# A change to a kernel

A Trainium2 kernel in Tile. Each change is traced through the code before it is run; then its result is given, and at the end why.

## The inputs

The reference program's inputs, by name, type and shape:

~~~text
L0_attn_hidden_states: float32 [8, 256, 128]
L0_attn_Wq: float32 [256, 128]
L0_attn_Wk: float32 [256, 128]
L0_attn_Wv: float32 [1024, 128]
L0_attn_Wo: float32 [128, 1024]
L0_attn_g_weight: float32 [64]
L0_ffn_gate_w: float32 [2, 128]
L0_ffn_w1: float32 [2, 128, 512]
L0_ffn_b1: float32 [2, 512]
L0_ffn_w2: float32 [2, 512, 128]
L0_ffn_b2: float32 [2, 128]
L0_ffn_sw1: float32 [128, 512]
L0_ffn_sb1: float32 [512]
L0_ffn_sw2: float32 [512, 128]
L0_ffn_sb2: float32 [128]
L1_attn_W_qkv: float32 [128, 384]
L1_attn_W_o: float32 [128, 128]
L1_ffn_Wg: float32 [8, 128]
L1_ffn_W1: float32 [8, 256, 128]
L1_ffn_W2: float32 [8, 256, 128]
L1_ffn_W3: float32 [8, 128, 256]
~~~

## The kernel

This version passes the check below. Parts that the changes do not touch are left out, as marked.

~~~python
import math
from contextlib import ExitStack
import numpy as np
import concourse.bass as bass
import concourse.tile as tile
from concourse import mybir
from concourse.masks import make_identity
from concourse._compat import with_exitstack
F32 = mybir.dt.float32
BF16 = mybir.dt.bfloat16
I32 = mybir.dt.int32
AF = mybir.ActivationFunctionType
ALU = mybir.AluOpType
AX = mybir.AxisListType
P = 128
B, T, D = 8, 256, 128
NT = B * T // P
TG = 4
NG = NT // TG
GW = TG * P
NH = 16
FD = 16
HD = 64
DH = 8
HID = 512
E, F = 8, 256
NFC = E * F // P
SN = 2 * TG + E - 1
SW = D + 2
SC = 3 * P
NEG = -1e30
LN_EPS = 1e-5
RMS_EPS = 1e-5
HEADS = [8 * f + 2 * i + j for f in range(2) for j in range(2) for i in range(4)]
S_GW, S_WG, S_B1, S_G, S_M2, S_END = 0, 2, 10, 22, 23, 25
C_COS, C_SIN, C_M2, C_M4, C_TRI, C_TWO, C_SEL, C_ONE, C_LOW, C_FULL, C_TILE, C_DEST, C_END = 0, 256, 512, 514, 518, 582, 614, 742, 746, 748, 752, 767, 775
# ... lines 37 to 83 left out
):
    nc = tc.nc
    early = ExitStack()
    dram = ctx.enter_context(tc.tile_pool(name="dram", bufs=1, space=bass.MemoryType.DRAM))
    cpool = ctx.enter_context(tc.tile_pool(name="const", bufs=1))
    xpool = ctx.enter_context(tc.tile_pool(name="x", bufs=6))
    gpool = ctx.enter_context(tc.tile_pool(name="group", bufs=2))
    hpool = ctx.enter_context(tc.tile_pool(name="hidden", bufs=4))
    spool = ctx.enter_context(tc.tile_pool(name="stat", bufs=4))
    first = ExitStack()
    w0pool = first.enter_context(tc.tile_pool(name="first", bufs=1, side="right"))
    layer0 = ExitStack()
    wpool = layer0.enter_context(tc.tile_pool(name="work", bufs=3))
    lpool = layer0.enter_context(tc.tile_pool(name="layer0", bufs=2))
    ps_a = early.enter_context(tc.tile_pool(name="ps_a", bufs=2, space=bass.MemoryType.PSUM))
    ps_m = early.enter_context(tc.tile_pool(name="ps_m", bufs=2, space=bass.MemoryType.PSUM))
    def m_bank(name):
        return ps_m.tile([P, 512], F32, tag="m", name=name)
    turns = [m_bank, m_bank]
    def bank(name):
        f = turns.pop(0)
        turns.append(f)
        return f(name)
    def load(src, cols, name, eng, pool=cpool):
        t = pool.tile([src.shape[0], cols], F32, tag=name, name=name, bufs=1)
        eng.dma_start(t, src)
        return t
    def load_x(g):
        t = xpool.tile([P, TG, D], F32, tag="x", name=f"x0_{g}")
        nc.sync.dma_start(
            t, x[g * GW : (g + 1) * GW, :].rearrange("(t p) d -> p t d", p=P)
        )
        return t
    def load_xt(g):
        t = lpool.tile([P, GW], F32, tag="xt", name=f"xt_{g}", bufs=NG)
        nc.sync.dma_start(t, xt[:, g * GW : (g + 1) * GW])
        return t
    xts = {0: load_xt(0)}
    wqk_sb = load(wqk, 512, "wqk", nc.scalar, lpool)
    sml = load(small, S_END, "sml", nc.gpsimd)
    cst = load(consts, C_END, "cst", nc.gpsimd)
    wv_sb = load(wv, 1024, "wv", nc.scalar, lpool)
    wo_raw = hpool.tile([P, 8 * D], F32, tag="hid", name="wo_raw")
    nc.scalar.dma_start(wo_raw, wo)
    xs = {0: load_x(0)}
    for g in range(1, NG):
        xts[g] = load_xt(g)
        xs[g] = load_x(g)
    w1_sb = load(w1, 3 * HID, "w1", nc.sync, w0pool)
    w2_sb = load(w2, 3 * HID, "w2", nc.sync, w0pool)
    b2_sb = load(b2, D, "b2", nc.gpsimd)
    wqkv_sb = load(wqkv, 3 * D, "wqkv", nc.gpsimd)
    wsw_sb = load(wsw, 2 * D, "wsw", nc.gpsimd)
    wo1_sb = load(wo1, D, "wo1", nc.gpsimd)
    ident = cpool.tile([P, P], F32, tag="ident", name="ident")
    make_identity(nc, ident)
    ident_bf = cpool.tile([P, P], BF16, tag="ident_bf", name="ident_bf")
    nc.vector.tensor_copy(ident_bf, ident)
    def blocks(name, inside, outside, lower):
        t = wpool.tile([P, SC], F32, tag="at", name=name)
        nc.gpsimd.memset(t, inside)
        for c in (0, 256):
            nc.gpsimd.affine_select(
                out=t[:, c : c + P],
                in_=t[:, c : c + P],
                compare_op=ALU.is_ge,
                fill=outside,
                base=0,
                pattern=[[-1 if lower else 1, P]],
                channel_multiplier=1 if lower else -1,
            )
        return t
    causal = lpool.tile([P, 2 * P], F32, tag="causal", name="causal", bufs=1)
    c1 = blocks("c1", 1.0, 0.0, False)
    for a in range(2):
        nc.vector.tensor_copy(causal[:, a * P : (a + 1) * P], c1[:, 0:P])
    neg = blocks("neg", 0.0, NEG, True)
    mask = cpool.tile([P, 4 * P], BF16, tag="mask", name="mask")
    for j in range(4):
        nc.vector.tensor_copy(mask[:, j * P : (j + 1) * P], neg[:, 0:P])
    before = cpool.tile([P, P], BF16, tag="before", name="before")
    nc.gpsimd.memset(before, 1.0)
    nc.gpsimd.affine_select(
        out=before,
        in_=before,
        compare_op=ALU.is_ge,
        fill=0.0,
        base=-1,
        pattern=[[1, P]],
        channel_multiplier=-1,
    )
    ones_bf = cpool.tile([P, P], BF16, tag="ones_bf", name="ones_bf")
    nc.gpsimd.memset(ones_bf, 1.0)
    slots = [
        dram.tile([SN * P, SW if g == NG - 1 else D], F32, tag=f"slots{g}", name=f"slots{g}")
        for g in range(NG)
    ]
    answers = [
        dram.tile(
            [2 * GW if g == NG - 1 else SN * P, D], F32, tag=f"answers{g}", name=f"answers{g}"
        )
        for g in range(NG)
    ]
    empty = cpool.tile([P, SW], F32, tag="empty", name="empty")
    nc.gpsimd.memset(empty, 0.0)
    nc.gpsimd.memset(empty[:, D + 1 : D + 2], 1e6)
    def emptied():
        for t in slots:
            nc.sync.dma_start(
                t.rearrange("(t p) w -> p t w", p=P),
                empty[:, : t.shape[1]].unsqueeze(1).broadcast_to([P, SN, t.shape[1]]),
            )
    def column(name, value):
        t = cpool.tile([P, 1], F32, tag=name, name=name)
        nc.gpsimd.memset(t, value)
        return t
    eps_ln = column("eps_ln", LN_EPS)
    eps_rms = column("eps_rms", RMS_EPS)
    rt_half = column("rt_half", math.sqrt(0.5))
    wo_sb = lpool.tile([P, 8, D], F32, tag="wo", name="wo_sb", bufs=1)
# ... lines 204 to 206 left out
    ones3 = cpool.tile([3, 1], F32, tag="ones3", name="ones3")
    nc.gpsimd.memset(ones3, 1.0)
    b2col = cpool.tile([P, 1], F32, tag="b2col", name="b2col")
    gcol = cpool.tile([P, 1], F32, tag="gcol", name="gcol")
    gdiff = cpool.tile([P, P], F32, tag="gdiff", name="gdiff")
    def network_constants():
        pb = bank("pb")
        nc.tensor.matmul(pb[:, 0:1], b2_sb, ones3, start=True, stop=True)
        nc.vector.tensor_copy(b2col, pb[:, 0:1])
        nc.vector.tensor_sub(gcol, sml[:, S_GW : S_GW + 1], sml[:, S_GW + 1 : S_GW + 2])
        nc.vector.tensor_copy(gdiff, gcol.broadcast_to([P, P]))
    def transposed(src, name, eng, pbank=None, dst=None):
        pt = (pbank or bank)(f"pt_{name}")
        for t in range(TG):
            nc.tensor.transpose(pt[:, t * P : (t + 1) * P], src[:, t, :], ident)
        if dst is None:
            dst = gpool.tile([P, GW], F32, tag="xT", name=f"xT_{name}")
        if eng is nc.scalar:
            nc.scalar.copy(dst, pt)
        else:
            nc.vector.tensor_copy(dst, pt)
        return dst
    def layernorm(r, name, y=None):
        return scaled_rows(r, name, spreads(r, name), y)
    def spreads(r, name):
        n = r.shape[1]
        mv = spool.tile([P, n, 2], F32, tag="mv", name=f"mv_{name}")
        for t in range(n):
            st = spool.tile([P, 6], F32, tag="bn", name=f"bn_{name}_{t}")
            nc.vector.bn_stats(st, r[:, t, :])
            nc.vector.bn_aggr(mv[:, t, :], st)
        sd = spool.tile([P, n], F32, tag="sd", name=f"sd_{name}")
        nc.scalar.activation(sd, mv[:, :, 1], AF.Sqrt, bias=eps_ln)
        rs = spool.tile([P, n], F32, tag="rs", name=f"rs_{name}")
        nc.vector.reciprocal(rs, sd)
        return mv, rs
    def scaled_rows(r, name, spread, y=None):
        mv, rs = spread
        n = r.shape[1]
        if y is None:
            y = xpool.tile([P, n, D], F32, tag="x", name=f"x_{name}")
        for t in range(n):
            nc.vector.tensor_scalar(
                y[:, t, :],
                r[:, t, :],
                mv[:, t, 0:1],
                rs[:, t : t + 1],
                ALU.subtract,
                ALU.mult,
            )
        return y
    SQ_SCALE = 0.25 * math.sqrt(0.5)
    def attention0():
        two = cst[:, C_TWO : C_TWO + 32]
        sel = cst[:, C_SEL : C_SEL + P]
        xsum = spool.tile([P, B], F32, tag="xsum", name="xsum", bufs=1)
        vsum = spool.tile([P, 8, B], F32, tag="vsum", name="vsum", bufs=1)
        rsT = [
            lpool.tile([P, 512], F32, tag=f"rsT{i}", name=f"rsT{i}", bufs=1) for i in range(2)
# ... lines 266 to 269 left out
        def project(g):
            xT = xts[g]
            qTs[g] = lpool.tile([P, 2, GW], F32, tag="qT", name=f"qT_{g}")
            kTs[g] = gpool.tile([P, 4, GW], F32, tag="kT", name=f"kT_{g}")
            vs[g] = [
                hpool.tile([P, 2, NH * HD], F32, tag="hid", name=f"v_{g}_{s}") for s in range(2)
            ]
            def queries(f):
                pq = bank(f"pq_{g}_{f}")
                nc.tensor.matmul(
                    pq, wqk_sb[:, f * P : (f + 1) * P], xT, start=True, stop=True
                )
                nc.scalar.copy(qTs[g][:, f, :], pq)
            def keys(f):
                pk = bank(f"pk_{g}_{f}")
                nc.tensor.matmul(
                    pk, wqk_sb[:, (2 + f) * P : (3 + f) * P], xT, start=True, stop=True
                )
                for j in range(2):
                    nc.vector.tensor_scalar_mul(
                        kTs[g][:, 2 * f + j, :], pk, sml[:, S_M2 + j : S_M2 + j + 1]
                    )
            def values(t, hf):
                pv = bank(f"pv_{g}_{t}_{hf}")
                w = slice(hf * 512, (hf + 1) * 512)
                nc.tensor.matmul(
                    pv, xT[:, t * P : (t + 1) * P], wv_sb[:, w], start=True, stop=True
                )
                nc.scalar.copy(vs[g][t // 2][:, t % 2, w], pv)
# ... lines 299 to 302 left out
            return out
        def sums():
            for g in range(NG):
                nc.vector.tensor_reduce(
# ... lines 307 to 323 left out
        def scores(n):
# ... lines 325 to 327 left out
            ps = ps_q.tile([P, 4, 512], F32, tag="q", name=f"s_{n}")
# ... lines 329 to 345 left out
            at = wpool.tile([P, 4, SC], F32, tag="at", name=f"at_{n}")
# ... lines 347 to 356 left out
        def attend0(n):
            b, s = n // 4, n % 4
            at, v = ats.pop(n), vs[b // 2][b % 2]
            py = ps_a.tile([P, 2, 2, P], F32, tag="a", name=f"py_{n}")
# ... lines 361 to 382 left out
            y = lpool.tile([P, 2, 2, P], F32, tag="y", name=f"y_{n}", bufs=15)
# ... lines 384 to 389 left out
            y2 = lpool.tile([P, 512], F32, tag="y2", name=f"y2_{n}", bufs=4)
# ... lines 391 to 393 left out
        def norms(b):
# ... lines 395 to 399 left out
            st = lpool.tile([P, 512], F32, tag="st", name=f"st_{b}", bufs=1)
            nc.vector.transpose(st, pm)
            sd = spool.tile([P, 16, 2], F32, tag="sdr", name=f"sdr_{b}")
# ... lines 403 to 411 left out
            rs = lpool.tile([P, 512], F32, tag="rs", name=f"rs_{b}", bufs=1)
            nc.vector.transpose(rs, rt)
            rs0[b] = rs
        def spread(b):
            rows = dram.tile([2, 4, 512], F32, tag="norms", name=f"nr_{b}", bufs=2)
            t = lpool.tile([P, 4, 512], F32, tag="bc", name=f"bc_{b}")
            for j in range(2):
                nc.sync.dma_start(rows[j], rs0[b][j:P:32, :])
            for j in range(2):
                nc.sync.dma_start(
                    t[j * HD : (j + 1) * HD], rows[j : j + 1].broadcast_to([HD, 4, 512])
                )
            for s in range(4):
                rs0[b, s] = t[:, s, :]
        def scaled(b, s):
            if b == B - 1:
                pb = bank(f"pbc_{b}{s}")
                r = slice(32 * s, 32 * s + 32)
                nc.tensor.matmul(pb, sel[r, :], rs0[b][r, :], start=True, stop=True)
            else:
                pb = rs0[b, s]
            yn = ys.pop(4 * b + s)
            nc.vector.tensor_mul(yn, yn, pb)
            ys[b, s] = yn.rearrange("p (c t) -> p c t", c=2)
        def outputs(b, q):
# ... lines 437 to 448 left out
            if t == 0:
                rs0["r", g] = gpool.tile([P, TG, D], F32, tag="r", name=f"r0_{g}")
# ... lines 451 to 454 left out
        def drain():
            both = lpool.tile([P, 2, GW], F32, tag="qT", name="x01_0")
            at = {"x0T": both[:, 0, :], "x1T": both[:, 1, :]}
            def buf(name, _):
                if name in at:
                    return at[name]
                return lpool.tile([P, GW], F32, tag="xt", name=f"h_{_}", bufs=NG)
            def f_bank(name):
                return ps_f.tile([P, 512], F32, tag="f", name=name)
            return ffn0(0, buf, f_bank, f_bank, lambda n: n % 2)
# ... lines 465 to 470 left out
        for n in range(n_steps + 8):
# ... lines 472 to 479 left out
            if n == n_steps:
                q_pool.close()
                ps_f = f_pool.enter_context(
                    tc.tile_pool(name="ps_f", bufs=4, space=bass.MemoryType.PSUM)
# ... lines 484 to 517 left out
    def ffn0(g, buf, pbank, obank, even):
        got, hq = {}, {}
        def turn():
            got["x"] = transposed(xs[g], f"f{g}", nc.scalar)
        def split():
            pd = bank(f"pd_{g}")
            nc.tensor.matmul(pd, gdiff, got["x"], start=True, stop=True)
            got[0] = buf("x0T", g)
            nc.vector.scalar_tensor_tensor(
                got[0], pd, 0.0, got["x"], ALU.is_ge, ALU.mult
            )
            got[1] = buf("x1T", g)
            nc.gpsimd.tensor_sub(got[1], got["x"], got[0])
        def up(n):
            k = (8 + n) % 12
            ph = pbank(f"ph_{g}_{n}")
            nc.tensor.matmul(
                ph,
                w1_sb[:, k * P : (k + 1) * P],
                got[("x", 0, 1)[n // 4]],
                start=True,
                stop=True,
            )
            h = hq[n] = buf("hq", f"{g}_{n}")
            bias = sml[:, S_B1 + k : S_B1 + k + 1]
            if even(n):
                nc.scalar.activation(h, ph, AF.Relu, bias=bias)
            else:
                nc.vector.tensor_scalar(h, ph, bias, 0.0, ALU.add, ALU.max)
        def down(n):
            k = (8 + n) % 12
            if n == 0:
                got["o"] = obank(f"pf_{g}")
            nc.tensor.matmul(
                got["o"],
                w2_sb[:, k * P : (k + 1) * P],
                hq.pop(n),
                start=(n == 0),
                stop=(n == 11),
            )
        def back():
            got["y"] = buf("hq", f"{g}_y")
            nc.scalar.activation(got["y"], got["o"], AF.Identity, bias=b2col)
        def ended():
            pt = pbank(f"pb_{g}")
            for t in range(TG):
                w = slice(t * P, (t + 1) * P)
                nc.tensor.transpose(pt[:, w], got["y"][:, w], ident)
            r = got["r"] = gpool.tile([P, TG, D], F32, tag="r", name=f"r1_{g}")
            nc.vector.tensor_add(r, pt.rearrange("p (t d) -> p t d", t=TG), xs[g])
            got["s"] = spreads(r, f"f{g}")
        def normed():
            xs[g] = scaled_rows(got["r"], f"f{g}", got["s"])
        out = [(turn,), (split,), (up, 0), (up, 1)]
        for n in range(2, 12):
            out += [(up, n), (down, n - 2)]
        return out + [(down, 10), (down, 11), (back,), (ended,), (normed,)]
    def in_line(lists):
        out = lists[0][:4]
        for i, pieces in enumerate(lists):
            body, ends = pieces[4:-2], pieces[-2:]
            if i + 1 < len(lists):
                after = lists[i + 1]
                body = body[:-4] + after[0:1] + body[-4:] + after[1:3]
                ends = ends[:1] + after[3:4] + ends[1:]
            out += body + ends
        return out
    def mid(name, g):
        return midpool.tile(
            [P, GW], F32, tag=name, name=f"{name}_{g}", bufs=3 if name == "hq" else 1
        )
    def o_bank(name):
        return ps_o.tile([P, 512], F32, tag="o", name=name)
    def a_bank(name):
        return ps_a.tile([P, 2, T], F32, tag="a", name=name).rearrange("p a t -> p (a t)")
    def q_banks(name):
        return ps_q.tile([P, 2, 512], F32, tag="q", name=name)
    def mid_done():
        nonlocal mpool
        mid_pools.close()
        first.close()
        mpool = ctx.enter_context(tc.tile_pool(name="layer2", bufs=2, side="right", reuse_waits="tile"))
        turns.append(o_bank)
    slot, later = [0], None
    slot_is, shares = {}, {}
    def second_half():
        fixed, queue = {}, []
        def at(s, *piece):
            fixed.setdefault(s, []).append(piece)
        nonlocal later
        later = at
        qms, prs, aug, ysb, yTs, pas, state, rs = {}, {}, {}, {}, {}, {}, {}, {}
        low, high = cst[:, C_LOW : C_LOW + 1], cst[:, C_LOW + 1 : C_LOW + 2]
        maxima = [
            lpool.tile([P, 2, P], F32, tag=f"mx{i}", name=f"mx{i}", bufs=1) for i in range(2)
        ]
        for t in maxima:
            nc.gpsimd.memset(t, 0.0)
        vaug = []
        for i in range(2):
            t = lpool.tile([P, TG, NH, 32], F32, tag=f"vaug{i}", name=f"vaug{i}", bufs=1)
            nc.gpsimd.memset(t, 1.0)
            vaug.append(t)
        rows = [slice(32 * i, 32 * i + 32) for i in range(4)]
        def pairs(name):
            return [
                ps_q.tile([P, 2, 512], F32, tag="q", name=f"{name}_{h}") for h in range(2)
            ]
        def inputs(g):
            rot = {}
            def turn():
                rot["x"] = transposed(xs[g], f"b{g}", nc.scalar)
                qT = lpool.tile([P, 2, GW], F32, tag="rq", name=f"rq_{g}")
                kT = gpool.tile([P, 4, GW], F32, tag="kT", name=f"kr_{g}")
                state[g] = qT, kT, vaug[g % 2]
            def rotated(n, part):
# ... lines 634 to 638 left out
                t = lpool.tile([P, 2, T], F32, tag="part", name=f"part_{g}_{n}{part}")
                nc.vector.scalar_tensor_tensor(
                    t,
                    pq.rearrange("p (s t) -> p s t", s=2),
                    1.0 / math.sqrt(DH) if n == 0 else 1.0,
                    cst[:, tab : tab + T].unsqueeze(1).broadcast_to([P, 2, T]),
                    ALU.mult,
                    ALU.mult,
                )
                rot[n, part] = t
                if part == 1:
                    full = lpool.tile([P, GW], F32, tag="rk", name=f"rk_{g}_{n}", bufs=1)
                    nc.gpsimd.tensor_add(
                        full.rearrange("p (s t) -> p s t", s=2), rot[n, 0], rot[n, 1]
                    )
                    rot[n] = full
            def masked(n):
                qT, kT, _ = state[g]
                if n == 0:
                    for j, rows_kept in enumerate((high, low)):
                        nc.scalar.activation(qT[:, j, :], rot[0], AF.Copy, scale=rows_kept)
                else:
                    for j in range(4):
                        nc.scalar.activation(
                            kT[:, j, :],
                            rot[1],
                            AF.Identity,
                            scale=cst[:, C_M4 + j : C_M4 + j + 1],
                            bias=cst[:, C_ONE + j : C_ONE + j + 1],
                        )
            def values():
                pv = bank(f"pw_{g}")
                for t in range(TG):
# ... lines 672 to 677 left out
                    )
                nc.scalar.copy(
                    vaug[g % 2][:, :, :, 0:DH].rearrange("p t h d -> p (t h) d"),
                    pv.rearrange("p (n d) -> p n d", d=DH),
# ... lines 682 to 738 left out
        def turn_maxima(b):
# ... lines 740 to 743 left out
            qms[b] = lpool.tile([P, 2, T], F32, tag="qm", name=f"qm_{b}")
# ... lines 745 to 753 left out
        def weights(b, part):
# ... lines 755 to 771 left out
            pr = hpool.tile([P, 4, 512], F32, tag="hid", name=f"pr_{b}{part}")
# ... lines 773 to 787 left out
        def attend1(b, j):
            va = state[b // 2][2]
            t, jp, jj = 2 * (b % 2), j // 2, j % 2
            if jj == 0:
                pas[b] = ps_a.tile([P, 2, T], F32, tag="a", name=f"pa_{b}{jp}")
# ... lines 793 to 804 left out
            if j == 0:
                ysb[b] = lpool.tile([P, 4, T], F32, tag="ya", name=f"ya_{b}", bufs=1)
            if jj == 1:
                nc.scalar.copy(ysb[b][:, 2 * jp : 2 * jp + 2, :], pa)
        def turned(b, q):
# ... lines 810 to 815 left out
            den = spool.tile([P, NH, 1], F32, tag="den", name=f"den_{b}{q}")
            nc.vector.reciprocal(den, heads[:, :, DH : DH + 1])
            if q == 0:
                aug[b] = lpool.tile([P, 2, D], F32, tag="y1", name=f"y1_{b}")
# ... lines 820 to 824 left out
        def back1(b):
            y = aug.pop(b)
            pt = bank(f"pyu_{b}")
            for q in range(2):
                nc.tensor.transpose(pt[:, q * P : (q + 1) * P], y[:, q, :], ident)
            yTs[b] = lpool.tile([P, T], F32, tag="y1T", name=f"y1T_{b}")
            nc.scalar.copy(yTs[b], pt[:, :T])
        def ended1(b):
# ... lines 833 to 843 left out
            if s == 0:
                rs[g] = gpool.tile([P, TG, D], F32, tag="r", name=f"r2_{g}")
# ... lines 846 to 852 left out
        def normed1(g, spread):
            pay = None
            if g == NG - 1:
                pay = [
                    route.tile([P, TG, SW], F32, tag=f"pay{r}", name=f"pay{g}{r}", bufs=1)
                    for r in range(2)
                ]
                xs[g] = scaled_rows(rs[g], f"b{g}", spread, pay[0][:, :, 0:D])
                nc.scalar.copy(pay[1][:, :, 0:D], xs[g])
            else:
                xs[g] = scaled_rows(rs[g], f"b{g}", spread)
            routed(g, pay, 12 * g + 22)
        nets = {}
        def routed(g, pay, s):
            turn, scores, chances, count, places = gates(g, xs[g], pay)
            def placed():
                slot_is[g], nets[g] = places()
            late = g == NG - 1
            for i, piece in zip((1, 2, 3, 4, 5) if late else (2, 3, 4, 5, 7), (turn, scores, count, placed, chances)):
                at(s + i, piece)
            for t in range(TG):
                at(s + (6 + t // 2 if late else 8 + t), sent, g, pay, t)
            at(s + (9 if late else 12), begun, g)
        def sent(g, pay, t):
            for r in range(2):
                i = nc.gpsimd.indirect_dma_start(
                    out=slots[g],
                    out_offset=bass.IndirectOffsetOnAxis(
                        ap=slot_is[g][:, t, r : r + 1], axis=0
                    ),
                    in_=pay[r][:, t, :] if pay else xs[g][:, t, :],
                    in_offset=None,
                )
                apart(i, f"slots{g}")
        def begun(g):
            queue.extend(networks(g, nets[g]))
# ... lines 889 to 899 left out
        while s < 6 * B or fixed or queue:
# ... lines 901 to 925 left out
            while n > 0 and queue:
                f, *a = queue.pop(0)
                n -= f(*a) is not False
            if 1 <= k <= 4 and 0 <= b - 1 < B:
                attend1(b - 1, k - 1)
            s += 1
    def gates(g, x3, pay):
        got = {}
        def turn():
            dst = route.tile([P, GW], F32, tag="gT", name=f"gT_{g}", bufs=1)
            got["xT"] = transposed(x3, f"g{g}", nc.scalar, dst=dst)
        def scores():
            pg = bank(f"pe_{g}")
            for t in range(TG):
                nc.tensor.matmul(
                    pg[:, E * t : E * (t + 1)],
                    got["xT"][:, t * P : (t + 1) * P],
                    sml[:, S_WG : S_WG + E],
                    start=True,
                    stop=True,
                )
            got["ranks"] = ranks(g, pg)
        def count():
            got["counts"] = counts(g, got["ranks"][2])
        return (
            turn,
            scores,
            lambda: chances(g, *got["ranks"], pay),
            count,
            lambda: places(g, got["counts"], got["ranks"][3]),
        )
    def ranks(g, pg):
        s = spool.tile([P, TG, E], F32, tag="gs", name=f"gs_{g}")
# ... lines 959 to 962 left out
        gt = spool.tile(shape, F32, tag="gt", name=f"gt_{g}", bufs=1)
        nc.vector.tensor_tensor(gt, other, own, ALU.is_gt)
        ge = spool.tile(shape, F32, tag="ge", name=f"ge_{g}", bufs=1)
        nc.vector.tensor_tensor(ge, other, own, ALU.is_ge)
        ge_f = ge.rearrange("p t a b -> p t (a b)")
        nc.vector.tensor_mul(
            ge_f,
            ge_f,
            cst[:, C_TRI : C_TRI + E * E].unsqueeze(1).broadcast_to([P, TG, E * E]),
        )
        nc.vector.tensor_max(gt, gt, ge)
        rank = spool.tile([P, TG, E], F32, tag="rank", name=f"rank_{g}")
        nc.vector.tensor_reduce(rank, gt, AX.X, ALU.add)
        chosen = route.tile([P, TG + 1, E], BF16, tag="chosen", name=f"chosen_{g}")
        nc.gpsimd.memset(chosen[:, TG, :], 0.0)
        nc.vector.tensor_single_scalar(chosen[:, 0:TG, :], rank, 2.0, op=ALU.is_lt)
        ranked = route.tile([P, TG, 2, E], F32, tag="ranked", name=f"ranked_{g}")
# ... lines 980 to 982 left out
    def chances(g, s, rank, chosen, ranked, pay):
        top = spool.tile([P, TG, 1], F32, tag="top", name=f"top_{g}")
        nc.vector.tensor_reduce(top, s, AX.X, ALU.max)
        nc.vector.tensor_sub(s, s, top.broadcast_to([P, TG, E]))
        ex = spool.tile([P, TG, E], F32, tag="ex", name=f"ex_{g}")
        nc.scalar.activation(ex, s, AF.Exp)
        num = spool.tile([P, TG, E], F32, tag="num", name=f"num_{g}")
        nc.vector.scalar_tensor_tensor(num, rank, 2.0, ex, ALU.is_lt, ALU.mult)
        den = spool.tile([P, TG, 1], F32, tag="gden", name=f"gden_{g}")
        nc.vector.tensor_reduce(den, num, AX.X, ALU.add)
        rec = spool.tile([P, TG, 1], F32, tag="grec", name=f"grec_{g}")
        nc.vector.reciprocal(rec, den)
        gt = spool.tile([P, TG, E], F32, tag="gate", name=f"gate_{g}")
        nc.vector.tensor_mul(gt, num, rec.broadcast_to([P, TG, E]))
        w = spool.tile([P, TG, 2, E], F32, tag="gw", name=f"gw_{g}")
        nc.vector.tensor_mul(w, ranked, gt.unsqueeze(2).broadcast_to([P, TG, 2, E]))
        if pay is None:
            shares[g] = spool.tile([P, TG, 2], F32, tag="share", name=f"share_{g}")
            nc.vector.tensor_reduce(shares[g], w, AX.X, ALU.add)
            return
        for n in range(2):
            nc.vector.tensor_reduce(pay[n][:, :, D : D + 1], w[:, :, n, :], AX.X, ALU.add)
            nc.vector.tensor_copy(
                pay[n][:, :, D + 1], cst[:, C_DEST + n : C_DEST + 2 * TG : 2]
            )
    def counts(g, chosen):
        n = TG
        pc = bank(f"pc1_{g}")
        pcv = pc[:, : E * (n + 1)].rearrange("p (t e) -> p t e", e=E)
        nc.tensor.matmul(
            pc[:, : E * (n + 1)],
            before,
            chosen.rearrange("p t e -> p (t e)"),
            start=True,
            stop=False,
        )
        for t in range(n):
            nc.tensor.matmul(
                pcv[:, t + 1 :, :],
                ones_bf,
                chosen[:, t : t + 1, :].broadcast_to([P, n - t, E]),
                start=False,
                stop=(t == n - 1),
            )
        cnt = spool.tile([P, n + 1, E], F32, tag="cnt", name=f"cnt_{g}", bufs=1)
        nc.vector.tensor_copy(cnt, pcv)
        return cnt
    def places(g, cnt, ranked):
        n = TG
        q = spool.tile([P, E, n], F32, tag="cq", name=f"cq_{g}", bufs=1)
        nc.vector.tensor_tensor(
            q,
            cnt[:, n, :].unsqueeze(2).broadcast_to([P, E, n]),
            cst[:, C_FULL : C_FULL + n].unsqueeze(1).broadcast_to([P, E, n]),
            ALU.is_gt,
        )
        tiles = spool.tile([P, E], F32, tag="tiles", name=f"tiles_{g}", bufs=1)
        nc.vector.tensor_reduce(tiles, q, AX.X, ALU.add)
        w = spool.tile([P, E, E], F32, tag="cw", name=f"cw_{g}", bufs=1)
        nc.vector.tensor_tensor(
            w,
            tiles.unsqueeze(1).broadcast_to([P, E, E]),
            cst[:, C_TRI : C_TRI + E * E].rearrange("p (a b) -> p a b", a=E),
            ALU.mult,
        )
        base = spool.tile([P, E], F32, tag="base", name=f"base_{g}", bufs=1)
        nc.vector.tensor_reduce(base, w, AX.X, ALU.add)
        place = spool.tile([P, n, E], F32, tag="place", name=f"place_{g}", bufs=1)
        nc.vector.scalar_tensor_tensor(
            place,
            base.unsqueeze(1).broadcast_to([P, n, E]),
            float(P),
            cnt[:, 0:n, :],
            ALU.mult,
            ALU.add,
        )
        pick2 = spool.tile([P, n, 2, E], F32, tag="pick2", name=f"pick2_{g}", bufs=1)
        nc.vector.tensor_tensor(
            pick2, ranked, place.unsqueeze(2).broadcast_to([P, n, 2, E]), ALU.mult
        )
        slot = spool.tile([P, n, 2], F32, tag="slot", name=f"slot_{g}", bufs=1)
        nc.vector.tensor_reduce(slot, pick2, AX.X, ALU.add)
        slot_i = spool.tile([P, n, 2], I32, tag="slot_i", name=f"slot_i_{g}", bufs=4)
        nc.vector.tensor_copy(slot_i, slot)
        nc.vector.tensor_add(base, base, tiles)
        u = spool.tile([P, SN, E], F32, tag="cu", name=f"cu_{g}", bufs=1)
        nc.vector.tensor_tensor(
            u,
            base.unsqueeze(1).broadcast_to([P, SN, E]),
            cst[:, C_TILE : C_TILE + SN].unsqueeze(2).broadcast_to([P, SN, E]),
            ALU.is_le,
        )
        nets = spool.tile([P, SN], F32, tag="nets", name=f"nets_{g}", bufs=1)
        nc.vector.tensor_reduce(nets, u, AX.X, ALU.add)
        nets_i = spool.tile([P, SN], I32, tag="nets_i", name=f"nets_i_{g}", bufs=3)
        nc.vector.tensor_scalar_min(nets_i, nets, float(E - 1))
        return slot_i, nets_i
    def apart(i, group):
        tc.declare_no_dep(i.ins, group=group, reason="each row is written once")
        tc.add_to_no_dep_group(group, i.ins)
    ahead = {"rows": [], "weights": []}
    fetched, spent = {"rows": 0, "weights": 0}, {"rows": 0, "weights": 0}
    def fetch(what, used=0):
        spent[what] += used
        while ahead[what] and fetched[what] - spent[what] < {"rows": 2, "weights": 4}[what]:
            f, *a = ahead[what].pop(0)
            f(*a)
            fetched[what] += 1
    def networks(g, nets_i):
        xg, xT, we, hT, di, gs = {}, {}, {}, {}, {}, {}
        n_chunks = -(-SN // TG)
        n_pairs = -(-SN // 2)
        last = g == NG - 1
        width = SW if last else D
        def net(i, engine):
            return nc.values_load(
                nets_i[0:1, i : i + 1],
                engines=[engine],
                min_val=0,
                max_val=E - 1,
                skip_runtime_bounds_check_because="a count of at most 8, and no more than 7",
            )
        def rows(c):
            k = min(TG, SN - c * TG)
            xg[c] = mpool.tile([P, TG, width], F32, tag="xg", name=f"xg_{g}{c}", bufs=3)
            nc.sync.dma_start(
                xg[c][:, :k, :],
                slots[g][c * GW : c * GW + k * P, :].rearrange("(t p) w -> p t w", p=P),
            )
        def weights(i):
            we[i] = mpool.tile([P, 2 * F], F32, tag="we", name=f"we_{g}{i}", bufs=5)
            nc.sync.dma_start(
                we[i],
                e12.rearrange("(e p) f -> e p f", p=P)[
                    bass.ds(net(i, mybir.EngineType.SP), 1)
                ].rearrange("e p f -> p (e f)"),
            )
        def turn_in(c):
            k = min(TG, SN - c * TG)
            pt = bank(f"px_{g}{c}")
            for t in range(k):
                nc.tensor.transpose(pt[:, t * P : (t + 1) * P], xg[c][:, t, 0:D], ident)
            xT[c] = mpool.tile([P, GW], F32, tag="xTs", name=f"xTs_{g}{c}")
            if slot[0] % 2 == 0 and slot[0] < LATE:
                nc.scalar.copy(xT[c][:, : k * P], pt[:, : k * P])
            else:
                nc.vector.tensor_copy(xT[c][:, : k * P], pt[:, : k * P])
            if last:
                gs[c] = spool.tile([P, TG], F32, tag="gs4", name=f"gs4_{g}{c}")
                nc.gpsimd.tensor_copy(gs[c][:, :k], xg[c][:, :k, D])
                di[c] = spool.tile([P, TG], I32, tag="di", name=f"di_{g}{c}")
                nc.gpsimd.tensor_copy(di[c][:, :k], xg[c][:, :k, D + 1])
            fetch("rows", 1)
        def up(i):
            m, a = divmod(i, 2)
            if i not in we:
                return False
            late = slot[0] >= LATE
            n = 2 if late and a == 0 and i + 1 < SN else 1
            ph = q_banks(f"pg_{g}{i}") if late else bank(f"pg_{g}{i}").unsqueeze(1)
            for b in range(n):
                x = xT[i // TG][:, (i % TG + b) * P : (i % TG + b + 1) * P]
                w = we.pop(i + b)
                for c in range(4):
                    cw = slice(c * P, (c + 1) * P)
                    nc.tensor.matmul(ph[:, b, cw], w[:, cw], x, start=True, stop=True)
            if a == 0:
                hT[m] = mpool.tile([P, 2, F], F32, tag="hT", name=f"hT_{g}{m}", bufs=3)
            h = hT[m][:, a : a + n, :]
            sl = mpool.tile([P, 2, F], F32, tag="sl", name=f"sg_{g}{i}")[:, :n, :]
            if late:
                nc.scalar.activation(sl, ph[:, :n, 0:F], AF.Silu)
                nc.vector.tensor_mul(h, ph[:, :n, F : 2 * F], sl)
            else:
                nc.scalar.activation(sl, ph[:, :n, 0:F], AF.Tanh, scale=0.5)
                nc.vector.scalar_tensor_tensor(sl, sl, 1.0, ph[:, :n, 0:F], ALU.add, ALU.mult)
                nc.vector.scalar_tensor_tensor(
                    h, sl, 0.5, ph[:, :n, F : 2 * F], ALU.mult, ALU.mult
                )
            fetch("weights", n)
        def down(m):
            k = min(2, SN - 2 * m)
            po = bank(f"pd1_{g}{m}")
            yg = mpool.tile([P, 2, D], F32, tag="yg", name=f"yg_{g}{m}", bufs=6)
            for a in range(k):
                net_i = net(2 * m + a, mybir.EngineType.PE)
                for c in range(2):
                    nc.tensor.matmul(
                        po[:, a * P : (a + 1) * P],
                        hT[m][:, a, c * P : (c + 1) * P],
                        e3_sb[:, bass.ds(net_i, 1), c * D : (c + 1) * D].rearrange(
                            "p e d -> p (e d)"
                        ),
                        start=(c == 0),
                        stop=(c == 1),
                    )
            if not last:
                nc.scalar.copy(
                    yg[:, :k, :], po[:, : k * P].rearrange("p (a d) -> p a d", a=k)
                )
                nc.sync.dma_start(
                    answers[g][2 * m * P : (2 * m + k) * P, :].rearrange(
                        "(a p) d -> p a d", p=P
                    ),
                    yg[:, :k, :],
                )
            for a in range(k if last else 0):
                c, t = divmod(2 * m + a, TG)
                gt = gs[c][:, t : t + 1]
                if a == 0:
                    nc.vector.tensor_scalar_mul(yg[:, a, :], po[:, a * P : (a + 1) * P], gt)
                else:
                    nc.scalar.activation(
                        yg[:, a, :], po[:, a * P : (a + 1) * P], AF.Copy, scale=gt
                    )
                j = nc.gpsimd.indirect_dma_start(
                    out=answers[g],
                    out_offset=bass.IndirectOffsetOnAxis(ap=di[c][:, t : t + 1], axis=0),
                    in_=yg[:, a, :],
                    in_offset=None,
                    bounds_check=2 * GW - 1,
                    oob_is_err=False,
                )
                apart(j, f"answers{g}")
            if m == n_pairs - 1:
                joined(g)
        ahead["rows"] += [(rows, c) for c in range(n_chunks)]
        ahead["weights"] += [(weights, i) for i in range(SN)]
        fetch("rows")
        fetch("weights")
        out = [(turn_in, 0)]
        for m in range(n_pairs + 2):
            for i in (2 * m, 2 * m + 1):
                if i < SN:
                    out.append((up, i))
                if i == 2 * m and m % 2 == 0 and m // 2 + 1 < n_chunks:
                    out.append((turn_in, m // 2 + 1))
            if m - 2 >= 0:
                out.append((down, m - 2))
        return out
    def joined(g):
        got = {}
        def begin():
            got["y"] = mpool.tile([P, TG, 2, D], F32, tag="yb", name=f"yb_{g}")
        def gathered(t):
            for r in range(2):
                nc.gpsimd.indirect_dma_start(
                    out=got["y"][:, t, r, :],
                    out_offset=None,
                    in_=answers[g],
                    in_offset=bass.IndirectOffsetOnAxis(
                        ap=slot_is[g][:, t, r : r + 1], axis=0
                    ),
                )
        def summed(t):
            y, z = got["y"][:, t, 0, :], got["y"][:, t, 1, :]
            nc.vector.scalar_tensor_tensor(
                y, y, shares[g][:, t, 0:1], xs[g][:, t, :], ALU.mult, ALU.add
            )
            nc.vector.scalar_tensor_tensor(y, z, shares[g][:, t, 1:2], y, ALU.mult, ALU.add)
        def loaded():
            a = answers[g].rearrange("(t p r) d -> p t r d", t=TG, r=2)
            for t in range(TG):
                nc.sync.dma_start(got["y"][:, t], a[:, t])
        def added(ts):
            r, y = got["y"][:, ts, 0, :], got["y"][:, ts, 1, :]
            nc.vector.tensor_add(r, r, y)
            nc.vector.tensor_add(r, r, xs[g][:, ts, :])
        def spread(ts):
            got["s", ts.start] = spreads(got["y"][:, ts, 0, :], f"o{g}{ts.start}")
        def stored(ts):
            y = scaled_rows(
                got["y"][:, ts, 0, :], f"o{g}", got["s", ts.start], got["y"][:, ts, 1, :]
            )
            nc.sync.dma_start(
                out[g * GW + ts.start * P : g * GW + ts.stop * P, :].rearrange(
                    "(t p) d -> p t d", p=P
                ),
                y,
            )
        s, every = slot[0], slice(0, TG)
        if g == NG - 1:
            later(s + 1, begin)
            later(s + 1, loaded)
            for h in range(2):
                for f in (added, spread, stored):
                    later(s + 1, f, slice(2 * h, 2 * h + 2))
        elif s < LATE:
            later(s + 3, begin)
            for t in range(TG):
                later(s + 3 + t, gathered, t)
                later(s + 5 + t, summed, t)
            later(s + 9, spread, every)
            later(s + 11, stored, every)
        else:
            later(s + 1, begin)
            for t in range(TG):
                later(s + 1, gathered, t)
                later(s + 2, summed, t)
            later(s + 2, spread, every)
            later(s + 3, stored, every)
    q_pool, f_pool = ExitStack(), ExitStack()
    ps_q = q_pool.enter_context(tc.tile_pool(name="ps_q", bufs=1, space=bass.MemoryType.PSUM))
    with (
        layer0,
# ... lines 1288 to 1295 left out
    route = ctx.enter_context(tc.tile_pool(name="route", bufs=3, reuse_waits="tile"))
    e3_sb = load(e3, E * F, "e3", nc.sync, route).rearrange("p (e d) -> p e d", e=E)
    lpool = ctx.enter_context(tc.tile_pool(name="layer1", bufs=2, reuse_waits="tile"))
    midpool = mid_pools.enter_context(tc.tile_pool(name="mid", bufs=1, side="right", reuse_waits="tile"))
    ps_q = ctx.enter_context(tc.tile_pool(name="ps_q", bufs=2, space=bass.MemoryType.PSUM, reuse_waits="tile"))
    ps_a = ctx.enter_context(tc.tile_pool(name="ps_a", bufs=1, space=bass.MemoryType.PSUM, reuse_waits="tile"))
    ps_m = ctx.enter_context(tc.tile_pool(name="ps_m", bufs=2, space=bass.MemoryType.PSUM, reuse_waits="tile"))
    ps_o = ctx.enter_context(tc.tile_pool(name="ps_o", bufs=1, space=bass.MemoryType.PSUM, reuse_waits="tile"))
    mpool = None
    FREE, LATE, LAST = 24, 6 * (B + 1), 6 * (B + 1) + 14
    with tc.manual_schedule(
        engines={mybir.EngineType.PE}
    ):
        second_half()
_ORDER = [
# ... lines 1311 to 1326 left out
def laid_out(i):
    def chunks(w, n):
        return w.reshape(n, P, -1).transpose(1, 0, 2).reshape(P, -1)
    order = np.array(
        [128 * n + 32 * a + 8 * ((j - 1) % 4) + d for n in range(2) for a in range(4) for j in range(4) for d in range(DH)]
    )
    w1 = np.concatenate([i["L0_ffn_w1"], i["L0_ffn_sw1"][None]])
    w2 = np.concatenate([i["L0_ffn_w2"], i["L0_ffn_sw2"][None]])
    b1 = np.concatenate([i["L0_ffn_b1"], i["L0_ffn_sb1"][None]])
    qkv = i["L1_attn_W_qkv"]
    return {
# ... lines 1338 to 1342 left out
        "small": np.concatenate(
            [
# ... lines 1345 to 1347 left out
                np.tile(i["L0_attn_g_weight"], 2)[:, None],
# ... lines 1349 to 1351 left out
        ),
        "b2": np.concatenate([i["L0_ffn_b2"], i["L0_ffn_sb2"][None]]),
        "w1": w1.transpose(1, 0, 2).reshape(P, -1),
        "w2": chunks(w2.reshape(12 * P, D), 12),
# ... lines 1356 to 1364 left out
def kernel(**inputs):
    import concourse.bacc as bacc
    from concourse.bass_utils import run_bass_kernel_spmd
    given = laid_out({k: np.asarray(v) for k, v in inputs.items()})
    nc = bacc.Bacc("TRN2", target_bir_lowering=False, num_devices=1)
    arrays, args = {}, []
    for name in _ORDER:
        a = np.ascontiguousarray(given[name])
        arrays[f"in_{name}"] = a
        args.append(
            nc.dram_tensor(
                f"in_{name}", a.shape, mybir.dt.from_np(a.dtype), kind="ExternalInput"
            ).ap()
        )
    args.append(nc.dram_tensor("out_0", (B * T, D), F32, kind="ExternalOutput").ap())
# ... lines 1380 to 1384 left out
~~~

## The check

Each version is built for the chip and then run in the instruction-level simulator with its race detector on. The run must end, and the outputs must be finite and agree with the reference within bounds. A version can fail by a data race, a semaphore race, a deadlock, NaN or inf, wrong values, a read of memory that it has not written, or a refusal by the build. The simulator fills memory that was never written with NaN and refuses most reads of bytes that still belong to an earlier tile. Tile gives a tile its slot at its first write; tiles of one tag take their slots in the order in which the code first writes them, while other ready work may be reordered; a deadlock over slots is found when the kernel is built. The race detector takes semaphore waits and drains, with what follows from them, as order. Queue order serves between TensorE's matmuls and transposes, except in the row-tile case below; on another engine it does not order a compute instruction's write after an earlier compute instruction's read, whatever the distance. It also counts as data races, when nothing orders them, two engines on one PSUM bank and 32-partition quadrant, reads included; two matmuls from different row tiles of one tiling mode into one bank and quadrant; and two Pool instructions in which different Q7 cores both read or both write the same 16 partitions, the cores being counted from each operand's start partition. A wait on an engine's compute instruction covers its earlier compute instructions. Most reads of SBUF or PSUM bytes last written under another tensor's name are refused, padding included.

## Change 1, to the kernel above

~~~diff
--- before.py
+++ after.py
@@ -179,10 +179,8 @@
         for g in range(NG)
     ]
     answers = [
-        dram.tile(
-            [2 * GW if g == NG - 1 else SN * P, D], F32, tag=f"answers{g}", name=f"answers{g}"
-        )
-        for g in range(NG)
+        dram.tile([SN * P, D], F32, tag=f"answers{g}", name=f"answers{g}")
+        for g in range(NG - 1)
     ]
     empty = cpool.tile([P, SW], F32, tag="empty", name="empty")
     nc.gpsimd.memset(empty, 0.0)
@@ -593,10 +591,18 @@
     def q_banks(name):
         return ps_q.tile([P, 2, 512], F32, tag="q", name=name)
     def mid_done():
-        nonlocal mpool
+        nonlocal mpool, evens
         mid_pools.close()
         first.close()
         mpool = ctx.enter_context(tc.tile_pool(name="layer2", bufs=2, side="right", reuse_waits="tile"))
+        evens = mpool.tile([P, GW], F32, tag="evens", name="evens", bufs=1)
+        nc.gpsimd.iota(
+            evens,
+            [[2, GW]],
+            base=0,
+            channel_multiplier=0,
+            allow_small_or_imprecise_dtypes=True,
+        )
         turns.append(o_bank)
     slot, later = [0], None
     slot_is, shares = {}, {}
@@ -1003,7 +1009,7 @@
         for n in range(2):
             nc.vector.tensor_reduce(pay[n][:, :, D : D + 1], w[:, :, n, :], AX.X, ALU.add)
             nc.vector.tensor_copy(
-                pay[n][:, :, D + 1], cst[:, C_DEST + n : C_DEST + 2 * TG : 2]
+                pay[n][:, :, D + 1], cst[:, C_DEST : C_DEST + 2 * TG : 2]
             )
     def counts(g, chosen):
         n = TG
@@ -1089,7 +1095,7 @@
             f(*a)
             fetched[what] += 1
     def networks(g, nets_i):
-        xg, xT, we, hT, di, gs = {}, {}, {}, {}, {}, {}
+        xg, xT, we, hT, ygs, ohs, gd = {}, {}, {}, {}, {}, {}, {}
         n_chunks = -(-SN // TG)
         n_pairs = -(-SN // 2)
         last = g == NG - 1
@@ -1128,10 +1134,8 @@
             else:
                 nc.vector.tensor_copy(xT[c][:, : k * P], pt[:, : k * P])
             if last:
-                gs[c] = spool.tile([P, TG], F32, tag="gs4", name=f"gs4_{g}{c}")
-                nc.gpsimd.tensor_copy(gs[c][:, :k], xg[c][:, :k, D])
-                di[c] = spool.tile([P, TG], I32, tag="di", name=f"di_{g}{c}")
-                nc.gpsimd.tensor_copy(di[c][:, :k], xg[c][:, :k, D + 1])
+                gd[c] = spool.tile([P, TG, 2], F32, tag="gd", name=f"gd_{g}{c}")
+                nc.gpsimd.tensor_copy(gd[c][:, :k, :], xg[c][:, :k, D : D + 2])
             fetch("rows", 1)
         def up(i):
             m, a = divmod(i, 2)
@@ -1176,36 +1180,48 @@
                         start=(c == 0),
                         stop=(c == 1),
                     )
-            if not last:
-                nc.scalar.copy(
-                    yg[:, :k, :], po[:, : k * P].rearrange("p (a d) -> p a d", a=k)
-                )
-                nc.sync.dma_start(
-                    answers[g][2 * m * P : (2 * m + k) * P, :].rearrange(
-                        "(a p) d -> p a d", p=P
-                    ),
-                    yg[:, :k, :],
-                )
-            for a in range(k if last else 0):
-                c, t = divmod(2 * m + a, TG)
-                gt = gs[c][:, t : t + 1]
-                if a == 0:
-                    nc.vector.tensor_scalar_mul(yg[:, a, :], po[:, a * P : (a + 1) * P], gt)
+            po = po[:, : k * P].rearrange("p (a d) -> p a d", a=k)
+            if last:
+                matched(m)
+                if m % 2 == 0:
+                    nc.scalar.copy(yg[:, :k, :], po)
                 else:
-                    nc.scalar.activation(
-                        yg[:, a, :], po[:, a * P : (a + 1) * P], AF.Copy, scale=gt
-                    )
-                j = nc.gpsimd.indirect_dma_start(
-                    out=answers[g],
-                    out_offset=bass.IndirectOffsetOnAxis(ap=di[c][:, t : t + 1], axis=0),
-                    in_=yg[:, a, :],
-                    in_offset=None,
-                    bounds_check=2 * GW - 1,
-                    oob_is_err=False,
-                )
-                apart(j, f"answers{g}")
+                    nc.vector.tensor_copy(yg[:, :k, :], po)
+                ygs[m] = yg
+                return
+            nc.scalar.copy(yg[:, :k, :], po)
+            nc.sync.dma_start(
+                answers[g][2 * m * P : (2 * m + k) * P, :].rearrange("(a p) d -> p a d", p=P),
+                yg[:, :k, :],
+            )
             if m == n_pairs - 1:
                 joined(g)
+        def matched(m):
+            for i in range(2 * m, min(2 * m + 2, SN)):
+                c, t = divmod(i, TG)
+                oh = mpool.tile([P, GW], F32, tag="oh", name=f"oh_{g}{i}", bufs=6)
+                nc.gpsimd.tensor_scalar(
+                    oh, evens, gd[c][:, t, 1:2], gd[c][:, t, 0:1], ALU.is_equal, ALU.mult
+                )
+                ohs[i] = oh
+        def placed_back(m):
+            if m == 0:
+                ohs["sum"] = o_bank(f"py_{g}")
+            yg = ygs.pop(m)
+            for a in range(min(2, SN - 2 * m)):
+                i = 2 * m + a
+                oh = ohs.pop(i)
+                for t in range(TG):
+                    w = slice(t * P, (t + 1) * P)
+                    nc.tensor.matmul(
+                        ohs["sum"][:, w],
+                        oh[:, w],
+                        yg[:, a, :],
+                        start=(i == 0),
+                        stop=(i == SN - 1),
+                    )
+            if m == n_pairs - 1:
+                ended2(g, ohs["sum"])
         ahead["rows"] += [(rows, c) for c in range(n_chunks)]
         ahead["weights"] += [(weights, i) for i in range(SN)]
         fetch("rows")
@@ -1219,7 +1235,9 @@
                     out.append((turn_in, m // 2 + 1))
             if m - 2 >= 0:
                 out.append((down, m - 2))
-        return out
+            if last and m - 3 >= 0:
+                out.append((placed_back, m - 3))
+        return out + ([(placed_back, n_pairs - 1)] if last else [])
     def joined(g):
         got = {}
         def begin():
@@ -1240,14 +1258,6 @@
                 y, y, shares[g][:, t, 0:1], xs[g][:, t, :], ALU.mult, ALU.add
             )
             nc.vector.scalar_tensor_tensor(y, z, shares[g][:, t, 1:2], y, ALU.mult, ALU.add)
-        def loaded():
-            a = answers[g].rearrange("(t p r) d -> p t r d", t=TG, r=2)
-            for t in range(TG):
-                nc.sync.dma_start(got["y"][:, t], a[:, t])
-        def added(ts):
-            r, y = got["y"][:, ts, 0, :], got["y"][:, ts, 1, :]
-            nc.vector.tensor_add(r, r, y)
-            nc.vector.tensor_add(r, r, xs[g][:, ts, :])
         def spread(ts):
             got["s", ts.start] = spreads(got["y"][:, ts, 0, :], f"o{g}{ts.start}")
         def stored(ts):
@@ -1261,13 +1271,7 @@
                 y,
             )
         s, every = slot[0], slice(0, TG)
-        if g == NG - 1:
-            later(s + 1, begin)
-            later(s + 1, loaded)
-            for h in range(2):
-                for f in (added, spread, stored):
-                    later(s + 1, f, slice(2 * h, 2 * h + 2))
-        elif s < LATE:
+        if s < LATE:
             later(s + 3, begin)
             for t in range(TG):
                 later(s + 3 + t, gathered, t)
@@ -1281,6 +1285,22 @@
                 later(s + 2, summed, t)
             later(s + 2, spread, every)
             later(s + 3, stored, every)
+    def ended2(g, sums):
+        r = gpool.tile([P, TG, D], F32, tag="r", name=f"r2_{g}")
+        for h in range(2):
+            ts = slice(2 * h, 2 * h + 2)
+            nc.vector.tensor_add(
+                r[:, ts, :],
+                sums[:, h * 2 * P : (h + 1) * 2 * P].rearrange("p (t d) -> p t d", t=2),
+                xs[g][:, ts, :],
+            )
+            y = scaled_rows(r[:, ts, :], f"o{g}{h}", spreads(r[:, ts, :], f"o{g}{h}"), r[:, ts, :])
+            nc.sync.dma_start(
+                out[g * GW + h * 2 * P : g * GW + (h + 1) * 2 * P, :].rearrange(
+                    "(t p) d -> p t d", p=P
+                ),
+                y,
+            )
     q_pool, f_pool = ExitStack(), ExitStack()
     ps_q = q_pool.enter_context(tc.tile_pool(name="ps_q", bufs=1, space=bass.MemoryType.PSUM))
     with (
@@ -1301,7 +1321,7 @@
     ps_a = ctx.enter_context(tc.tile_pool(name="ps_a", bufs=1, space=bass.MemoryType.PSUM, reuse_waits="tile"))
     ps_m = ctx.enter_context(tc.tile_pool(name="ps_m", bufs=2, space=bass.MemoryType.PSUM, reuse_waits="tile"))
     ps_o = ctx.enter_context(tc.tile_pool(name="ps_o", bufs=1, space=bass.MemoryType.PSUM, reuse_waits="tile"))
-    mpool = None
+    mpool = evens = None
     FREE, LATE, LAST = 24, 6 * (B + 1), 6 * (B + 1) + 14
     with tc.manual_schedule(
         engines={mybir.EngineType.PE}
~~~

### Trace

1. Hunks in order.
 - `answers`: the last group's DRAM tile goes; NG-1 remain, each [15·128, 128] (SN = 2·4+8-1 = 15).
 - `mid_done`: new tile `evens` [P, 512] F32 in `mpool`, bufs 1, filled by a Pool iota.
 - `chances`: column D+1 of both `pay` tiles now takes `C_DEST` step 2 without `+ n`.
 - `networks`: dicts `ygs, ohs, gd` replace `di, gs`.
 - `turn_in`: `gd` [P, 4, 2] F32 from xg columns D and D+1.
 - `down`: the last group copies po to yg and keeps it. The scaling, the scatter and `apart` on answers go.
 - `matched`: tag "oh", bufs 6, Pool tensor_scalar.
 - `placed_back`: accumulates into an `o_bank` tile, PSUM tag "o", bufs 1.
 - The order list: `placed_back(m - 3)` per trip and one at the end.
 - `joined`: the last group's branch goes, with `loaded` and `added`.
 - `ended2`: tag "r" in gpool, adds, layernorm, store. `evens = None` is initialised.

2. Names and scopes. `nonlocal mpool, evens` meets `mpool = evens = None` in the enclosing function, and `mid_done` then assigns it. `evens` is filled in the routine that opens `mpool`, and every `matched` call follows the creation of tiles in that pool. Its bytes are written under its own name before the first read. Closed.

3. Are the iota and the compare exact? Values are 0, 2, …, 1022 in F32. The destination column was used before as row `2·token + r` (`"(t p r) d"`), so the r = 0 entries are 2·token for both copies of a token. Rows never filled hold 1e6 in D+1 and 0 in D, so they match nothing and give zero. `is_equal` then `mult` by the gate yields gate at the matching token. The operands are SBUF only, so Pool can access them.

4. Does `gd` read written bytes? `xg` for the last group has width SW = 130 and `rows` fills `[:, :k, :]`. The copy takes `[:, :k, D : D + 2]`, all loaded. For chunk 3, k = 3; `matched` reads t = i % 4 up to i = 14, so t = 2. Inside.

5. Shapes of `placed_back`. lhsT is `oh[:, w]` (128 slot rows by 128 tokens) and rhs is `yg[:, a, :]` (128 slot rows by 128). The output is 128 tokens by 128 in columns w of one 2 KiB bank. Legal. For m = 7 there is one tile, i = 14, which carries `stop`.

6. Slots for "oh" and "yg". `down(m)` runs at trip m+2 and `placed_back(m)` at trip m+3, after `down(m+1)`. At most two pairs are live: 4 of 6 "oh" slots and 2 of 6 "yg" slots. No cycle there.

7. Accumulation flags: do the four column blocks survive `start=(i == 0)`? At i = 0 the matmuls for t = 0, 1, 2, 3 all carry start, into the same bank and the same quadrants. The Trainium skill's PSUM page states that a first_mm matmul clears the written bits of the whole 2 KiB bank on the quadrants it writes, not only of its own columns. After t = 3 only columns 384..511 have their bits set. At i = 1 without start, t = 0 finds clear bits and overwrites, so tile 0's contribution to tokens 0..383 is lost; only t = 3 keeps it. Those rows belong to the first net that has tokens, so on a chip the results would be wrong. That is one fault, if the kernel gets so far.

8. The bank itself: who else takes tag "o"? `o_bank` returns `ps_o.tile(..., tag="o")` and `ps_o` has bufs=1. `mid_done` ends with `turns.append(o_bank)`, so `o_bank` is in `bank()`'s rotation from then on. `ohs["sum"] = o_bank(f"py_{g}")` takes the only slot at the first matmul of `placed_back(0)`, and the tile is last read in `ended2`, after `placed_back(7)`. Does any `bank()` call fall between?

9. The order list for n_pairs = 8, n_chunks = 4:
 - m = 3: up(6), up(7), down(1), placed_back(0). The sum takes slot "o".
 - m = 4: up(8), turn_in(3), up(9), down(2), placed_back(1).
 - m = 5: up(10), up(11), down(3), placed_back(2).
 - m = 6: up(12), up(13), down(4), placed_back(3).
 - m = 7: up(14), down(5), placed_back(4).
 - m = 8: down(6), placed_back(5).
 - m = 9: down(7), placed_back(6).
 - then placed_back(7), which calls `ended2`.

 `turn_in` calls `bank(f"px_...")` and every `down` calls `bank(f"pd1_...")`. If late, `up` takes `q_banks`, otherwise `bank` too. That is at least seven `bank()` calls after the sum's first write: turn_in(3) and down(2) to down(7). With a rotation of three or four, at least one of them draws `o_bank`.

10. Can the drawn tile get its slot? Take down(3) as the one that draws it. Its first matmul comes after the sum's first write, so it waits for the sum to be released. The release waits for the adds in `ended2`, which need every `placed_back`. `placed_back(3)` reads `ygs[3]`, copied from that very po. The wait is circular through data, whatever the issue order. If turn_in(3) draws it instead, xT[3] feeds up(12) to up(14), then down(6) and down(7), then placed_back(6) and (7): the same circle. PE stands under `manual_schedule` besides, so its later matmuls queue behind the blocked one.

11. Could another user of "o" break the circle, or an unseen line take `o_bank` out of `turns`? The only printed edit of `turns` after set-up is the append, and the diff touches none. A longer rotation, with a fourth member, would still reach `o_bank` once within seven calls. In the earlier code the rotation was safe because each tile drawn from it was read out right after its own matmuls; the long-lived sum is new.

12. Remaining places.
 - `ended2` splits the columns as h·256..h·256+255 with t = 2, matching `xs[g][:, ts, :]`. `scaled_rows` in place on r is elementwise.
 - The tag "r" slot is free after earlier groups' norms.
 - `return` inside `down` for `last` gives None, which is not False, so the queue counts it.
 - `joined` is no longer called for the last group, and nothing printed reads `answers[NG-1]`.
 - Space: `mpool` grows by 2 KiB (evens) plus 12 KiB (oh). The total is not formed here.

13. Forecast. Two faults stand: the bank-wide clear of step 7, which would give wrong values on a chip, and the circular slot wait of steps 8 to 10. The second holds on every schedule and is found when the kernel is built, so it is met before any value is computed. A deadlock over the single "o" slot is expected. The space total is the main uncertainty.

Verdict before the run: it deadlocks (chance of passing: 2 in 100).

### Result

The version deadlocked.

~~~text
DeadlockException: Deadlock detected!
Tile oh_310_5550 (needed by I-5551, InstTensorScalarPtr from kernel.py::1203) is waiting for a slot of tag 'oh' of pool 'layer2' (bufs=6); all of that tag's slots are held by oh_34_5435, oh_35_5437, oh_36_5478, oh_37_5480, oh_38_5516, oh_39_5518.
Tile pd1_33_5466 (needed by I-5471, InstMatmult from kernel.py::1174) is waiting for a slot of tag 'o' of pool 'ps_o' (bufs=1); all of that tag's slots are held by py_3_5383.
If the tiles on a line above must be live at the same time, raise bufs= for their tag or give some of them another tag.
  line 1400, in kernel: with tile.TileContext(nc) as tc:
~~~

## Why change 1 failed

Another version passed the same check. Against the failing version:

~~~diff
--- before.py
+++ after.py
@@ -1206,6 +1206,7 @@
                 ohs[i] = oh
         def placed_back(m):
             if m == 0:
+                turns.remove(o_bank)
                 ohs["sum"] = o_bank(f"py_{g}")
             yg = ygs.pop(m)
             for a in range(min(2, SN - 2 * m)):
@@ -1217,8 +1218,8 @@
                         ohs["sum"][:, w],
                         oh[:, w],
                         yg[:, a, :],
-                        start=(i == 0),
-                        stop=(i == SN - 1),
+                        start=(i == 0 and t == 0),
+                        stop=(i == SN - 1 and t == TG - 1),
                     )
             if m == n_pairs - 1:
                 ended2(g, ohs["sum"])
~~~

`placed_back(0)` runs `ohs["sum"] = o_bank(f"py_{g}")`. Tag "o" of `ps_o` has bufs=1, and the tile stays live until `ended2`, which runs only after `placed_back(7)`. After `mid_done`'s `turns.append(o_bank)`, `bank()` still has `o_bank` in its rotation, and `down(m)` calls `bank(f"pd1_{g}{m}")`.

The message names the colliding draw: `pd1_33_5466` (g = 3, m = 3) waits for "o", held by `py_3_5383`. The sum is released after `placed_back(3)`, which needs `ygs[3]`, copied from that same po, so the wait is a circle.

The "oh" line of the message is likely a consequence. In the order list `placed_back(2)` follows `down(3)`, and PE is under `manual_schedule`, so tiles i = 4 and 5 are never read. Tiles 4 to 9 then hold all six slots, and `oh_310_5550` (i = 10, from `matched(5)`) waits.

The repair's `turns.remove(o_bank)`, placed before the sum takes its slot, takes `o_bank` out of the rotation. That cures the cycle, since no later `bank()` call can draw "o". In the kernel before the change the same rotation was protected because the printed users' bank tiles were evacuated by reads following their own matmuls. The deciding rule comes from the code and the message: one slot, and a holder whose release depends on the waiter.

On a chip. The build stops while the instructions are being ordered, so no program exists and nothing reaches a chip.

The trace in hindsight. Steps 8 to 10 decided it, and step 10 even took `down(3)`, the draw the message names. Recounted: seven `bank()` calls (`turn_in(3)`, `down(2)` to `down(7)`) follow the sum's first write, enough for the rotation to reach `o_bank` at least once.

Step 6's count of two live pairs holds in code order; with PE blocked, the six "oh" slots are never freed.

Step 7's second fault, all four column blocks carrying `start=(i == 0)` in one bank, was not run. The passing version does not have it: `start=(i == 0 and t == 0)` clears the bits once. The space doubt of step 12 is not what stopped the build. Step 12's remark on tag "r" rested partly on left-out lines.

To carry over. When a change makes a PSUM accumulator live across many queued steps, check whether its tag's only slot is also handed out by a shared rotation such as `bank()`, and whether a tile drawn in between feeds that accumulator. When column blocks whose accumulations are open at the same time share a bank, check also that only the first matmul issued there carries `start`.
